# A change to a kernel

A Trainium2 kernel in raw Bass. Each change is traced through the code before it is run; then its result is given, and at the end why.

## The inputs

The reference program's inputs, by name, type and shape:

~~~text
x: float32 [5000, 128]
src: int32 [85000]
dst: int32 [85000]
L0_gnn_W: float32 [128, 128]
L0_gnn_b: float32 [128]
L1_gnn_W_edge: float32 [128, 256]
L1_gnn_W_node: float32 [128, 128]
L1_gnn_b_node: float32 [128]
L2_gnn_W1: float32 [128, 128]
L2_gnn_a_src1: float32 [16, 8]
L2_gnn_a_dst1: float32 [16, 8]
L2_gnn_b1: float32 [128]
L2_gnn_W2: float32 [128, 128]
L2_gnn_a_src2: float32 [16, 8]
L2_gnn_a_dst2: float32 [16, 8]
L2_gnn_b2: float32 [128]
L3_gnn_Wq: float32 [128, 128]
L3_gnn_bq: float32 [128]
L3_gnn_Wk: float32 [128, 128]
L3_gnn_bk: float32 [128]
L3_gnn_Wv: float32 [128, 128]
L3_gnn_bv: float32 [128]
L3_gnn_Wskip: float32 [128, 128]
L3_gnn_bskip: float32 [128]
~~~

## The kernel

This version passes the check below. Parts that the changes do not touch are left out, as marked.

~~~python
from contextlib import ExitStack
import concourse.bass as bass
from concourse import mybir
F32 = mybir.dt.float32
BF16 = mybir.dt.bfloat16
I32 = mybir.dt.int32
ALU = mybir.AluOpType
ACT = mybir.ActivationFunctionType
AX = mybir.AxisListType
P = 128
G = 8
RING = 4
H = 2
SLOTS = 8
# ... lines 15 to 17 left out
SOFTMAX_EPS = 1e-16
class Count:
    def __init__(self, sem, per=1, by=1):
        self.sem, self.per, self.by, self.base = sem, per, by, 0
    def __call__(self, r, k=None):
        return self.sem, (r * self.per + (self.per if k is None else k + 1)) * self.by + self.base
    def close(self, rounds):
        self.base += rounds * self.per * self.by
class Place:
    def __init__(self, i, k, g, n):
        self.i, self.k, self.g, self.n = i, k, g, n
        self.q = k % 2
    def plus(self, d):
        at = self.k + d
# ... lines 32 to 34 left out
def sweep(eng, n, turn, early=0, late=0):
# ... lines 36 to 44 left out
def program(nc, x, src, dst, w0, b0, w_edge, w_node, b_node, w1, as1, ad1, b1, w2, as2, ad2, b2,
            wq, bq, wk, bk, wv, bv, wskip, bskip, out):
    N, D = x.shape
    E = src.shape[0]
    T = -(-E // P)
    NB = -(-N // P)
    NP = NB * P
    STEPS = T + NB - 1
    NG = -(-STEPS // G)
    SC = -(-(NG * G) // P)
    SP_ = SC * P
    FULL, REST = N // P, N % P
    UNITS = NB // H
    HEADS1, HEADS3 = as1.shape[0], 2
    Q_SCALE = float(D // HEADS3) ** -0.5
    DH = D + HEADS1
    PLACES, STRIDE, BANK = 9, 170, 512
# ... lines 62 to 70 left out
    ctx = ExitStack()
    with ctx:
        def sb(name, shape, dt=F32):
            return ctx.enter_context(nc.sbuf_tensor(name, shape, dt))
        def sem(name):
            return ctx.enter_context(nc.semaphore(name))
        X = sb("X", [P, NB, D])
        acc = sb("acc", [P, NB + G, DH])
        nodeQ = sb("nodeQ", [P, NB, D])
        nodeD = sb("nodeD", [P, NB, 3, HEADS1], BF16)
        nodeMS = sb("nodeMS", [P, NB, 2, HEADS1])
        nodeS, nodeM = nodeMS[:, :, 0, :], nodeMS[:, :, 1, :]
# ... lines 83 to 93 left out
        ident = sb("ident", [P, P])
# ... lines 95 to 99 left out
        consts = sb("consts", [P, 4, 1])
        moments = sb("moments", [P, SLOTS, H, 8])
        wbuf = sb("wbuf", [P, 3, 4 * D])
        bias = sb("bias", [P, 8, D])
        srcI = sb("srcI", [P, RING, G], I32)
        O = sb("O", [P, 2, G, P])
        Ob = sb("Ob", [P, RING, G, P], BF16)
        Ot = sb("Ot", [P, RING, G, P], BF16)
        Ot32 = sb("Ot32", [P, 2, G, P])
        V = sb("V", [P, 2, G, DH])
# ... lines 110 to 123 left out
        newM2 = sb("newM2", [P, 2, G, HEADS1], BF16)
        diff = sb("diff", [P, 2, HEADS1])
        resc = sb("resc", [P, 2, HEADS1])
# ... lines 127 to 134 stand in the diff
        def wide(ap, n):
            return ap.unsqueeze(len(ap.shape)).to_broadcast([*ap.shape, n])
        def heads(ap, h):
            return ap.rearrange("p g (h c) -> p g h c", h=h)
# ... lines 139 to 144 left out
        def loaded(eng, which, table, g, n, most, of=None):
# ... lines 146 to 150 left out
        index, staged, onehot, onehot32, turned, onehotT, turned32, toedge, prodded, logit, logitT, segmax, segT, flagged, lastmaxed, \
            lastmax1ed, lastmax2ed, nmax, pens, tmaxed, resets, carried, forward, newMed, newM1ed, newM2ed, drop, rescale, noted, counted, \
            maxedge, belowed, bound, factor, weight, values, emptied, sums, scaled, added = credited = [
                Count(sem(name)) for name in (
# ... lines 155 to 158 left out
        noted.per = G
        ring_rows = [Count(sem(f"rows{r}"), 1, 16 * G) for r in range(RING)]
        ring_hot = [Count(sem(f"hot{r}"), 1, 16) for r in range(RING)]
# ... lines 162 to 179 stand in the diff
        work = nodeQ[:, :, :].rearrange("p b f -> p (b f)")
        vsb = work[:, 0:1024]
        row = [work[0:1, k * 1024:(k + 1) * 1024] for k in range(2, 5)]
        flatA = psA[:, :, :].rearrange("p g w -> p (g w)")
        vall = [psD[:, :, :].rearrange("p a b -> p (a b)")]
        psN = flatA[:, 0:1024].rearrange("p (a e) -> p a e", e=P)
        sidx_i = sb("sidx_i", [P, SC], I32)
        sidx = sb("sidx", [P, 5, SC])
# ... lines 188 to 194 stand in the diff
        flatG = GT[:, :, :, :].rearrange("p r g w -> p (r g w)")
        rows = [flatG[:, i * SP_:(i + 1) * SP_].rearrange("p (c e) -> p c e", c=SC) for i in range(6)]
        assert 6 * SP_ <= RING * G * 2 * D and T <= 1024 and SP_ <= 1024
        W0, WEA, WEB, WN, W1R, W2R, WQR, WKR, WVR, WSR = range(10)
        WT0, WTE, WTN = wbuf[:, 0, 0:D], wbuf[:, 0, D:3 * D], wbuf[:, 0, 3 * D:4 * D]
        WG = [wbuf[:, 1, 0:D + 2 * HEADS1], wbuf[:, 1, 2 * D:3 * D + 2 * HEADS1]]
        WX = wbuf[:, 2, :]
        e_rows = dst_pad.rearrange("(t e) -> t e", e=P)
        s_rows = src_pad.rearrange("(t e) -> t e", e=P)
        with nc.Block() as block:
            @block.sync
            def _(eng):
                eng.dma_start(dst_pad[0:E].rearrange("(a n) -> a n", a=8), dst.rearrange("(a n) -> a n", a=8))\
                   .then_inc(load_sem, 16)
                eng.dma_start(src_pad[0:E].rearrange("(a n) -> a n", a=8), src.rearrange("(a n) -> a n", a=8))\
                   .then_inc(load_sem, 16)
                eng.dma_start(X[:, 0:FULL, :], x[0:FULL * P, :].rearrange("(b p) f -> p b f", p=P)).then_inc(load_sem, 16)
                eng.wait_ge(c_sem, 3)
                eng.dma_start(X[0:REST, FULL, :], x[FULL * P:N, :]).then_inc(load_sem, 16)
                eng.dma_start(dst_pad[E:(T + 1) * P].rearrange("(a k n) -> a k n", a=1, k=2),
                              padrow[:, :, 0:((T + 1) * P - E) // 2]).then_inc(load_sem, 16)
                eng.dma_start(src_pad[E:(T + 1) * P].rearrange("(a k n) -> a k n", a=1, k=2),
                              zrow[:, :, 0:((T + 1) * P - E) // 2]).then_inc(load_sem, 16)
# ... lines 218 to 227 stand in the diff
                for c in credited:
                    c.base = RING * c.per
                    eng.sem_inc(c.sem, c.base)
                eng.memset(zrow, 0).then_inc(c_sem, 1)
                eng.memset(padrow, 2 * NP).then_inc(c_sem, 1)
                eng.memset(X[:, FULL, :], 0.0).then_inc(c_sem, 1)
                eng.memset(ident[:, :], 0.0).then_inc(c_sem, 1)
# ... lines 235 to 238 left out
                eng.affine_select(out=ident[:, :], in_=ident[:, :], compare_op=ALU.not_equal, fill=1.0,
                                  base=0, pattern=[[-1, P]], channel_multiplier=1).then_inc(c_sem, 1)
                eng.affine_select(out=hmask[:, :], in_=hmask[:, :], compare_op=ALU.is_ge, fill=0.0,
                                  base=0, pattern=[[-(D // HEADS1), HEADS1]], channel_multiplier=1).then_inc(c_sem, 1)
                eng.wait_ge(c_sem, 11)
                eng.affine_select(out=hmask[:, :], in_=hmask[:, :], compare_op=ALU.is_ge, fill=0.0,
                                  base=D // HEADS1 - 1, pattern=[[D // HEADS1, HEADS1]],
# ... lines 246 to 250 left out
            def _(eng):
# ... lines 252 to 274 left out
        with nc.Block() as block:
            @block.vector
            def _(eng):
                count = 0
                def do(op, *a, **k):
                    nonlocal count
                    if count:
                        eng.wait_ge(prepared, count)
                    op(*a, **k).then_inc(prepared, 1)
                    count += 1
# ... lines 285 to 302 left out
                for k, slot in enumerate((W1R, W2R)):
                    do(eng.tensor_copy, WG[k][:, 0:D], wraw[:, slot, :])
                for k, slot in enumerate((WKR, WVR, WQR, WSR)):
                    do(eng.tensor_copy, WX[:, k * D:(k + 1) * D], wraw[:, slot, :])
# ... lines 307 to 312 stand in the diff
                eng.wait_ge(fetched, 16 * 2 * SC)
# ... lines 314 to 405 left out
        banks = [psA[:, 2 * r:2 * r + 2, :] for r in range(4)] + [
# ... lines 407 to 414 left out
        class Home:
            def __init__(self, Y, YT, front, back):
                self.Y, self.YT, self.front, self.back = Y, YT, front, back
        slots = [slice(r * H, (r + 1) * H) for r in range(SLOTS)]
        turned_hots = Ot32[:, :, :, :].rearrange("p q g e -> p (q g) e")
# ... lines 420 to 425 stand in the diff
                r = u % SLOTS
                mine = slots[r]
# ... lines 428 to 434 left out
            def at(self, t):
                return t[:, self.u * H:(self.u + 1) * H, :]
        def units(last):
            for t in range(2 * UNITS - 1 + last):
                yield unit_at(t, usual)
# ... lines 440 to 443 left out
        def bias_row(k, width=1):
            return bias[:, k:k + width, :].rearrange("p k f -> p (k f)").unsqueeze(1).to_broadcast([P, H, width * D])
        def slot_free(eng, n, c):
            if n.u >= SLOTS:
                eng.wait_ge(*c(n.u - SLOTS))
# ... lines 449 to 451 left out
        def row_slot_free(eng, n):
            if n.u >= SLOTS:
                eng.wait_ge(*stored[n.u % SLOTS](n.u // SLOTS - 1))
        def flip_y(eng, n, c):
            for g in range(H):
                ins = eng.transpose(n.turned[:, g, :], n.Y[:, g, :], ident[:, :])
            ins.then_inc(c.sem, 1)
        def product(eng, n, w, c):
            for g in range(H):
                ins = eng.matmul(n.ps[:, g, 0:w.shape[1]], n.YT[:, g, :], w, start=True, stop=True)
            ins.then_inc(c.sem, 1)
        def store_rows(eng, n, table, of, after):
            eng.wait_ge(*after(n.u))
            eng.dma_start(n.at(table.rearrange("(b p) f -> p b f", p=P)), of[:, :, 0:table.shape[1]])\
               .then_inc(stored[n.u % SLOTS].sem, 16)
        def store_nodes(eng, u, table):
            n = Unit(u)
            eng.wait_ge(*kept(u))
            to = n.at(table.rearrange("(b p) f -> p b f", p=P))
            eng.dma_start(to[:, :, 0:D], n.at(selfX)).then_inc(rows_stored.sem, 16)
            eng.dma_start(to[:, :, D:DH], n.at(nodeS)).then_inc(rows_stored.sem, 16)
# ... lines 473 to 475 left out
        def close_stored():
            for r in range(SLOTS):
                stored[r].close(len(range(r, UNITS, SLOTS)))
# ... lines 479 to 486 left out
        def norm_root(eng, n):
            eng.wait_ge(*aggregated(n.u))
            eng.activation(n.st[2][:, 0:H].unsqueeze(2), n.moments[:, :, 1:2], ACT.Sqrt, bias=consts[:, 3, :]).then_inc(root.sem, 1)
        def norm_scale(eng, n):
            eng.wait_ge(*root(n.u))
            eng.reciprocal(n.st[1][:, 0:H], n.st[2][:, 0:H]).then_inc(inverse.sem, 1)
            eng.wait_ge(*inverse(n.u))
            eng.scalar_tensor_tensor(out=n.st[0][:, 0:H].unsqueeze(2), in0=n.moments[:, :, 0:1], scalar=-1.0,
                                     in1=n.st[1][:, 0:H].unsqueeze(2), op0=ALU.mult, op1=ALU.mult).then_inc(shifted.sem, 1)
        def norm_relu(eng, n):
            eng.wait_ge(*shifted(n.u))
            for g in range(H):
                ins = eng.activation(n.Y[:, g, :], X[:, n.u * H + g, :], ACT.Relu, bias=n.st[0][:, g:g + 1],
                                     scale=n.st[1][:, g:g + 1])
            ins.then_inc(normed.sem, 1)
        norm_counts = (stats, aggregated, root, inverse, shifted, normed)
        def copy_turned(eng, n, after, c):
            eng.wait_ge(*after(n.u))
            eng.copy(n.YT, n.turned).then_inc(c.sem, 1)
        def close(counts, rounds):
            for c in counts:
                c.close(rounds)
# ... lines 509 to 511 left out
                def _(eng):
                    for unit in units(3):
                        if n := unit(0):
                            slot_free(eng, n, normed)
                            norm_moments(eng, n)
                        if n := unit(2):
                            norm_scale(eng, n)
# ... lines 519 to 527 left out
                def _(eng):
                    for u in range(UNITS):
                        n = Unit(u)
                        store_rows(eng, n, table, n.Y, normed)
# ... lines 532 to 555 left out
            def __init__(self, table):
                self.table = table
# ... lines 558 to 598 left out
            def sync(self, eng):
                for u in range(UNITS):
                    n = Unit(u, self.home)
                    store_rows(eng, n, self.table, n.Y, kept)
            def over(self):
                close(self.counts, UNITS)
                close((own, shared), NB // G)
                close_stored()
        class MlpToGat:
            home, last, per_turn = in_mlp_pass, 7, 4
            counts = (made, biased, xnew, *norm_counts, flip2, lhs2, made2, kept)
            def __init__(self, table):
                self.table = table
# ... lines 612 to 648 left out
            def sync(self, eng):
                for u in range(UNITS):
                    store_nodes(eng, u, self.table)
            def over(self):
                close(self.counts, UNITS)
                close((own, shared), NB // G)
                rows_stored.close(2 * UNITS)
# ... lines 656 to 664 left out
        def gat_rows(eng, n):
            eng.wait_ge(*made2(n.u))
            eng.copy(n.at(nodeMS[:, :, :, :].rearrange("p b k h -> p b (k h)")), n.ps[:, :, D:D + 2 * HEADS1])
            eng.copy(n.at(selfX), n.ps[:, :, 0:D]).then_inc(kept.sem, 1)
        gat_counts = (flip2, lhs2, made2, kept)
        def weighted_mean(eng, n, h, op, eps):
            c = D // h
            of = n.at(acc)[:, :, 0:D + h].rearrange("p g (h c) -> p g h c", h=h)
            den = n.st[0][:, 0:H * h].rearrange("p (g h) -> p g h", h=h)
            eng.tensor_scalar(den.unsqueeze(3), of[:, :, :, c:c + 1], eps, None, op).then_inc(own.sem, 1)
            eng.wait_ge(*own(n.u))
            eng.reciprocal(den, den).then_inc(denom.sem, 1)
            eng.wait_ge(*denom(n.u))
# ... lines 678 to 846 stand in the diff
                eng.wait_ge(*release(p.g - RING))
# ... lines 848 to 863 left out
        def rows_to_edges(eng, p, b, half=None):
# ... lines 865 to 882 left out
        def add_to_x(eng, c):
            for q in range(4):
                part = X[:, q * NB // 4:(q + 1) * NB // 4, :]
# ... lines 886 to 918 left out
                def _(eng):
                    fetch_groups(eng, NG, table, sums)
# ... lines 921 to 1009 left out
        def mlp_pass(table, phase):
            with nc.Block() as block:
                @block.gpsimd
                def _(eng):
                    fetch_groups(eng, NG, table, prodded)
                @block.sync
                def _(eng):
                    sweep(eng, NG, lambda p: load_hots(eng, p, (onehot32,), (turned32,)))
                    phase.sync(eng)
# ... lines 1019 to 1038 left out
                def _(eng):
# ... lines 1040 to 1055 left out
                def _(eng):
                    def turn(p):
# ... lines 1058 to 1070 left out
                        begin_units(eng, phase, phase.tensor, p, 1)
                    sweep(eng, NG, turn, early=1)
                    rest_of_units(eng, phase, phase.tensor)
# ... lines 1074 to 1080 stand in the diff
            f0 = 0 if gat else D
            flatT = psT[:, :, :].rearrange("p g e -> p (g e)").bitcast(F32)
            logT, segR = flatT[0:HG, 0:P], flatT[:, P:P + HG]
            maxima = psS[:, 0:G * (h + 1)].rearrange("p (g w) -> p g w", g=G)
# ... lines 1085 to 1092 stand in the diff
                return ap.rearrange("p (h g) -> p h g", g=G)
            def act_stage(eng, p):
                b = loaded(eng, "staged", blk, p.g, G, NB - 1)
                if isinstance(p.g, int) and p.g == 0:
                    eng.wait_ge(*parted(0))
# ... lines 1098 to 1113 left out
            def act_note(eng, p):
# ... lines 1115 to 1117 left out
                for j in range(G):
                    if j:
                        eng.wait_ge(*noted(p.g, j - 1))
                    else:
                        eng.wait_ge(*noted(p.g - 1))
                    apart(eng)
                    eng.copy(at_block(nodeM, b[j], h), by_step(newM[:, p.q, 0:HG])[:, :, j]).then_inc(noted.sem, 1)
            def act_rescale(eng, p):
                eng.wait_ge(*drop(p.g))
# ... lines 1127 to 1135 stand in the diff
                eng.activation(factors, by_head(below[:, p.q, 0:HG]), ACT.Exp).then_inc(factor.sem, 1)
                eng.wait_ge(*sums(p.g - 2))
                v = V[:, p.q, :, 0:VW].rearrange("p g (h c) -> p g h c", h=h)
                eng.activation(v[:, :, :, C:C + 1], by_head(below[:, p.q, 0:HG]).unsqueeze(3), ACT.Exp).then_inc(weight.sem, 1)
# ... lines 1140 to 1176 left out
            def pe_sums(eng, p, off):
                eng.wait_ge(*values(p.g))
                eng.wait_ge(*weight(p.g))
                eng.wait_ge(*onehot32(p.g))
# ... lines 1181 to 1187 stand in the diff
                rest = shares
                eng.tensor_copy(nodeD[:, :, 0, :], top(nodeM)).then_inc(parted.sem, 1)
                eng.tensor_tensor(rest, nodeM, top(nodeM), ALU.subtract).then_inc(parted.sem, 1)
                eng.wait_ge(*parted(0, 1))
                eng.tensor_copy(nodeD[:, :, 1, :], top(rest)).then_inc(parted.sem, 1)
                eng.tensor_tensor(nodeD[:, :, 2, :], rest, top(rest), ALU.subtract).then_inc(parted.sem, 1)
                eng.tensor_tensor(nodeS, nodeS, nodeM, ALU.add).then_inc(parted.sem, 1)
# ... lines 1195 to 1220 left out
            def dve_lastmax(eng, p):
# ... lines 1222 to 1224 left out
                of, rest = lastmax[:, p.q, :, 0:h], lastmax1[:, p.q, :, 0:h]
# ... lines 1226 to 1277 left out
            def dve_add(eng, p):
# ... lines 1279 to 1281 left out
                eng.wait_ge(*added(p.g - 1))
                eng.tensor_tensor(a, a, wide(resc[:, p.q, 0:h], C + 1), ALU.mult).then_inc(scaled.sem, 1)
# ... lines 1284 to 1294 stand in the diff
                        load_hots(eng, p, (nmax, onehot32), (toedge if gat else turned32, maxedge))
                        eng.wait_ge(*segmax(p.g - RING))
                        apart(eng)
# ... lines 1298 to 1303 stand in the diff
                        if p.has(RING):
# ... lines 1305 to 1315 left out
                        if p.has(0):
                            act_weight(eng, p)
                            if gat:
# ... lines 1319 to 1324 stand in the diff
                        if p.has(-2):
# ... lines 1326 to 1331 stand in the diff
                            pe_sums(eng, p.plus(-2), off)
# ... lines 1333 to 1340 left out
                        if p.has(2):
                            if gat:
                                pe_toedge(eng, p.plus(2))
# ... lines 1344 to 1354 stand in the diff
                    eng.memset(lastmax[:, :, :, h:h + 1], 0.0)
                    eng.memset(lastmax1[:, :, :, h:h + 1], 0.0)
                    def turn(p):
# ... lines 1358 to 1368 left out
                        else:
# ... lines 1370 to 1372 left out
                            if p.has(0):
# ... lines 1374 to 1381 stand in the diff
                            dve_below(eng, p)
                        if gat and p.has(1):
                            dve_lastmax(eng, p.plus(1))
                        if p.has(0):
                            dve_values(eng, p)
# ... lines 1387 to 1398 stand in the diff
        norm_phase(T0)
        with nc.Block() as block:
            @block.vector
            def _(eng):
# ... lines 1403 to 1414 stand in the diff
          "L3_gnn_bv", "L3_gnn_Wskip", "L3_gnn_bskip"]
# ... lines 1416 to 1430 left out
~~~

## The check

Each version is built for the chip and then run in the instruction-level simulator with its race detector on. The run must end, and the outputs must be finite and agree with the reference within bounds. A version can fail by a data race, a semaphore race, a deadlock, NaN or inf, wrong values, a read of memory that it has not written, or a refusal by the build. The simulator fills memory that was never written with NaN and refuses most reads of bytes that still belong to an earlier tile.

## Change 1, to the kernel above

~~~diff
--- before.py
+++ after.py
@@ -127,8 +127,9 @@
         below = sb("below", [P, 2, G * HEADS1])
         st = sb("st", [P, 3, SLOTS, H * HEADS1])
         psT = ctx.enter_context(nc.psum_tensor("psT", [P, G, P], BF16))
-        psD = ctx.enter_context(nc.psum_tensor("psD", [P, G, P], F32))
-        psS = ctx.enter_context(nc.psum_tensor("psS", [P, 512], F32))
+        psDS = ctx.enter_context(nc.psum_tensor("psDS", [P, 3 * BANK], F32))
+        psD = psDS[:, 0:2 * BANK].rearrange("p (g e) -> p g e", g=G)
+        psS = psDS[:, 2 * BANK:3 * BANK]
         psA = ctx.enter_context(nc.psum_tensor("psA", [P, G, 256], F32))
         def top(ap):
             return ap.bitcast(BF16)[..., 1::2]
@@ -162,18 +163,19 @@
         ring_hotT = [Count(sem(f"hotT{r}"), 1, 16) for r in range(RING)]
         iota_laid = sem("iota_laid")
         ring_first = [Count(sem(f"first{r}"), 1, 16) for r in range(RING)]
-        whole, whole_exp = Count(sem("whole"), 9), Count(sem("whole_exp"), 2)
+        whole, whole_exp = Count(sem("whole"), 13), Count(sem("whole_exp"), 2)
         shared, own, denom, mean, made, biased, xnew, stats, aggregated, shifted, root, \
-            inverse, normed, flip2, lhs2, made2, kept, lowered, powered, made3, skipped, noted_rows = (
+            inverse, normed, flip2, lhs2, made2, kept, lowered, powered, made3, skipped, noted_rows, own_row = (
                 Count(sem(name)) for name in (
                     "shared", "own", "denom", "mean", "made", "biased", "xnew", "stats",
                     "aggregated", "shifted", "root", "inverse", "normed", "flip2", "lhs2", "made2",
-                    "kept", "lowered", "powered", "made3", "skipped", "noted_rows"))
+                    "kept", "lowered", "powered", "made3", "skipped", "noted_rows", "own_row"))
+        raised = Count(sem("raised"))
         stored = [Count(sem(f"stored{r}"), 1, 16) for r in range(SLOTS)]
         out_sem = sem("out_stored")
         leaned = Count(sem("leaned"), 4)
         rows_stored = Count(sem("rows_stored"), 1, 16)
-        restarted, parted = Count(sem("restarted")), Count(sem("parted"), 6)
+        restarted, parted, queried = Count(sem("restarted")), Count(sem("parted"), 6), Count(sem("queried"), 4)
         load_sem, c_sem = sem("load"), sem("const")
         zrow, padrow = (acc[0:1, 2 * k:2 * k + 2, 0:P].bitcast(I32) for k in range(2))
         rowi = [t[0:1, :, :].rearrange("p g e -> p (g e)").bitcast(I32) for t in (O[:, 0], O[:, 1])]
@@ -188,7 +190,7 @@
         tb_i = sb("tb_i", [P, 2, SC], I32)
         iota_i = sb("iota_i", [P, P], I32)
         hmask = sb("hmask", [P, HEADS1])
-        acol = sb("acol", [P, 4])
+        acol = sb("acol", [P, 6])
         adiag = sb("adiag", [P, 4, HEADS1])
         ones_row = sb("ones_row", [1, P])
         wraw = V[:, :, :, :].rearrange("p a g e -> p (a g e)")[:, 0:10 * D].rearrange("p (k f) -> p k f", f=D)
@@ -218,10 +220,11 @@
                 for slot, w in ((W0, w0), (WEA, w_edge[:, 0:D]), (WEB, w_edge[:, D:2 * D]), (WN, w_node), (W1R, w1),
                                 (W2R, w2), (WQR, wq), (WKR, wk), (WVR, wv), (WSR, wskip)):
                     eng.dma_start(wraw[:, slot, :], w).then_inc(load_sem, 16)
-                for k, b in enumerate((b0, b_node, b1, b2, bk, bv, bq, bskip)):
+                for k, b in ((0, b0), (1, b_node), (3, b2), (4, bk), (5, bv), (6, bq), (7, bskip)):
                     eng.dma_start(bias[:, k, :], b.rearrange("(a f) -> a f", a=1).to_broadcast([P, D])).then_inc(load_sem, 16)
                 for k, a in enumerate((as1, ad1, as2, ad2)):
                     eng.dma_start(acol[:, k:k + 1], a.rearrange("h (c o) -> (h c) o", o=1)).then_inc(load_sem, 16)
+                eng.dma_start(acol[:, 4:5], b1.rearrange("(f o) -> f o", o=1)).then_inc(load_sem, 16)
                 eng.wait_ge(load_sem, 16 * 28)
             @block.gpsimd
             def _(eng):
@@ -307,6 +310,7 @@
                 do(eng.tensor_scalar, bias[:, 6, :], bias[:, 6, :], Q_SCALE, None, ALU.mult)
                 do(eng.memset, acc[:, NB:NB + G, :], 0.0)
                 do(eng.memset, deg[:, :], 0.0)
+                do(eng.tensor_scalar, acol[:, 5:6], acol[:, 4:5], -1.0, None, ALU.mult)
                 eng.wait_ge(weights_turned, 2)
                 for k in range(2):
                     do(eng.tensor_copy, WG[k][:, D:D + 2 * HEADS1], psS[:, 64 * k:64 * k + 2 * HEADS1])
@@ -420,6 +424,8 @@
         beside_rows = [[GT[:, r // 2, r % 2 * 4 + 2 * k:r % 2 * 4 + 2 * k + H, D:2 * D] for r in range(SLOTS)] for k in range(2)]
         usual = Home([Ys[:, s, :] for s in slots], [YTs[:, s, :] for s in slots], banks, banks)
         in_sum_pass = Home([Y2s[:, s, :] for s in slots], [turned_hots[:, s, :] for s in slots], banks[3:4], banks[4:6])
+        in_dot_pass = Home([Ot32[:, 0, s, :] for s in slots[0:G // H]] + [Ot32[:, 1, s, :] for s in slots[0:G // H]],
+                           [None] * SLOTS, [None], [banks[0]])
         in_mlp_pass = Home(*beside_rows, [banks[2], banks[6]], [banks[3], banks[7]])
         class Unit:
             def __init__(self, u, home=usual):
@@ -678,169 +684,200 @@
             eng.tensor_tensor(heads(n.Y, h), of[:, :, :, 0:c], wide(den, c), ALU.mult).then_inc(mean.sem, 1)
         shares = prod[:, :, :].rearrange("p g e -> p (g e)")[:, 0:NB * HEADS1].rearrange("p (b h) -> p b h", b=NB)
         sums_of_weights = acc[:, 0:NB, :].rearrange("p b (h c) -> p b h c", h=HEADS1)[:, :, :, D // HEADS1:]
-        def self_shares_1(eng):
+        def shares_1(eng):
+            eng.wait_ge(*noted(NG - 1))
             eng.tensor_tensor(shares, nodeM, nodeS, ALU.max).then_inc(whole.sem, 1)
             eng.wait_ge(*whole(0, 0))
             eng.tensor_tensor(nodeM, nodeM, shares, ALU.subtract).then_inc(whole.sem, 1)
             eng.tensor_tensor(nodeS, nodeS, shares, ALU.subtract).then_inc(whole.sem, 1)
-        def self_shares_exp(eng):
+        def shares_exp(eng):
             eng.wait_ge(*whole(0, 1))
             eng.activation(nodeM, nodeM, ACT.Exp).then_inc(whole_exp.sem, 1)
             eng.wait_ge(*whole(0, 2))
             eng.activation(nodeS, nodeS, ACT.Exp).then_inc(whole_exp.sem, 1)
-        def self_shares_2(eng):
+        LAST_BLOCK = (NG - 1) * G - (T - 1)
+        def shares_2(eng, part):
+            blocks = (slice(0, LAST_BLOCK), slice(LAST_BLOCK, NB))[part]
+            s, m, own_s, w = (t[:, blocks, :] for t in (shares, nodeM, nodeS, sums_of_weights))
+            k = 3 + 5 * part
             eng.wait_ge(*whole(0, 2))
             eng.wait_ge(*whole_exp(0, 0))
-            eng.tensor_tensor(shares.unsqueeze(3), sums_of_weights, nodeM.unsqueeze(3), ALU.mult).then_inc(whole.sem, 1)
-            eng.wait_ge(*whole(0, 3))
+            eng.tensor_tensor(s.unsqueeze(3), w, m.unsqueeze(3), ALU.mult).then_inc(whole.sem, 1)
+            eng.wait_ge(*whole(0, k))
             eng.wait_ge(*whole_exp(0, 1))
-            eng.tensor_tensor(shares, shares, nodeS, ALU.add).then_inc(whole.sem, 1)
-            eng.wait_ge(*whole(0, 4))
-            eng.tensor_scalar(shares, shares, SOFTMAX_EPS, None, ALU.add).then_inc(whole.sem, 1)
-            eng.wait_ge(*whole(0, 5))
-            eng.reciprocal(shares, shares).then_inc(whole.sem, 1)
-            eng.wait_ge(*whole(0, 6))
-            eng.tensor_tensor(nodeM, nodeM, shares, ALU.mult).then_inc(whole.sem, 1)
-            eng.tensor_tensor(nodeS, nodeS, shares, ALU.mult).then_inc(whole.sem, 1)
-            eng.wait_ge(*whole(0, 8))
-        def self_and_sums(eng, n):
+            eng.scalar_tensor_tensor(out=s, in0=s, scalar=SOFTMAX_EPS, in1=own_s, op0=ALU.add, op1=ALU.add).then_inc(whole.sem, 1)
+            eng.wait_ge(*whole(0, k + 1))
+            eng.reciprocal(s, s).then_inc(whole.sem, 1)
+            eng.wait_ge(*whole(0, k + 2))
+            eng.tensor_tensor(m, m, s, ALU.mult).then_inc(whole.sem, 1)
+            eng.tensor_tensor(own_s, own_s, s, ALU.mult).then_inc(whole.sem, 1)
+            eng.wait_ge(*whole(0, k + 4))
+        def weighed_sums(eng, n):
             c = D // HEADS1
             of = n.at(acc)[:, :, 0:DH].rearrange("p g (h c) -> p g h c", h=HEADS1)
-            eng.tensor_tensor(heads(n.Y, HEADS1), of[:, :, :, 0:c], wide(n.at(nodeM), c), ALU.mult).then_inc(own.sem, 1)
+            eng.tensor_tensor(heads(n.Y, HEADS1), of[:, :, :, 0:c], wide(n.at(nodeM), c), ALU.mult).then_inc(mean.sem, 1)
+        def weighed_self(eng, n):
+            c = D // HEADS1
             eng.tensor_tensor(heads(n.Y2, HEADS1), heads(n.at(selfX), HEADS1), wide(n.at(nodeS), c), ALU.mult)\
-               .then_inc(denom.sem, 1)
-            eng.wait_ge(*denom(n.u))
-            eng.tensor_tensor(n.Y, n.Y, n.Y2, ALU.add).then_inc(mean.sem, 1)
-        def plus_row(eng, n, k):
-            eng.wait_ge(*mean(n.u))
-            eng.tensor_tensor(n.Y, n.Y, bias_row(k), ALU.add).then_inc(biased.sem, 1)
-        def gat_to_gat(table):
-            with nc.Block() as block:
-                @block.vector
-                def _(eng):
-                    self_shares_1(eng)
-                    self_shares_2(eng)
-                    for unit in units(8):
-                        if n := unit(0):
-                            slot_free(eng, n, flip2)
-                            self_and_sums(eng, n)
-                            plus_row(eng, n, 2)
-                            eng.wait_ge(*biased(n.u))
-                            eng.tensor_scalar(n.Y2, n.Y, 0.0, None, ALU.min).then_inc(lowered.sem, 1)
-                        if n := unit(4):
-                            eng.wait_ge(*powered(n.u))
-                            eng.scalar_tensor_tensor(out=n.Y, in0=n.Y2, scalar=-1.0, in1=n.Y, op0=ALU.add,
-                                                     op1=ALU.max).then_inc(normed.sem, 1)
-                @block.scalar
-                def _(eng):
-                    self_shares_exp(eng)
-                    for unit in units(8):
-                        if n := unit(2):
-                            eng.wait_ge(*lowered(n.u))
-                            eng.activation(n.Y2, n.Y2, ACT.Exp).then_inc(powered.sem, 1)
-                        if n := unit(6):
-                            copy_turned(eng, n, flip2, lhs2)
-                        if n := unit(8):
-                            gat_rows(eng, n)
-                @block.tensor
-                def _(eng):
-                    for unit in units(8):
-                        if n := unit(6):
-                            slot_free(eng, n, kept)
-                            eng.wait_ge(*normed(n.u))
-                            flip_y(eng, n, flip2)
-                        if n := unit(8):
-                            eng.wait_ge(*lhs2(n.u))
-                            product(eng, n, WG[1], made2)
-                @block.sync
-                def _(eng):
-                    for u in range(UNITS):
-                        store_nodes(eng, u, table)
-            close((whole, whole_exp), 1)
-            close((own, denom, mean, biased, lowered, powered, normed, *gat_counts), UNITS)
-            rows_stored.close(2 * UNITS)
-        def gat_to_dot(table):
-            with nc.Block() as block:
-                @block.vector
-                def _(eng):
-                    self_shares_1(eng)
-                    self_shares_2(eng)
-                    for unit in units(8):
-                        if n := unit(0):
-                            slot_free(eng, n, flip2)
-                            self_and_sums(eng, n)
-                            eng.wait_ge(leaned.sem, leaned.base)
-                            eng.wait_ge(*mean(n.u))
-                            eng.tensor_tensor(n.at(X), n.at(X), n.Y, ALU.add).then_inc(xnew.sem, 1)
-                        if n := unit(1):
-                            eng.wait_ge(*xnew(n.u))
-                            norm_moments(eng, n)
-                        if n := unit(2):
-                            norm_scale(eng, n)
-                        if n := unit(6):
-                            row_slot_free(eng, n)
-                            eng.wait_ge(*made2(n.u))
-                            eng.tensor_tensor(n.R, n.ps, bias_row(4, 2), ALU.add).then_inc(kept.sem, 1)
-                        if n := unit(8):
-                            eng.wait_ge(*made3(n.u))
-                            eng.scalar_tensor_tensor(out=n.at(nodeQ), in0=n.ps[:, :, 0:D], scalar=Q_SCALE, in1=bias_row(6),
-                                                     op0=ALU.mult, op1=ALU.add).then_inc(lowered.sem, 1)
-                            eng.tensor_tensor(n.at(X), n.ps[:, :, D:2 * D], n.at(X), ALU.add).then_inc(skipped.sem, 1)
-                @block.scalar
-                def _(eng):
-                    self_shares_exp(eng)
-                    for unit in units(8):
-                        if n := unit(1):
-                            norm_root(eng, n)
-                        if n := unit(2):
-                            norm_relu(eng, n)
-                        if n := unit(4):
-                            copy_turned(eng, n, flip2, lhs2)
-                @block.tensor
-                def _(eng):
-                    for unit in units(8):
-                        if n := unit(4):
-                            slot_free(eng, n, lowered)
-                            slot_free(eng, n, skipped)
-                            eng.wait_ge(*normed(n.u))
-                            flip_y(eng, n, flip2)
-                        if n := unit(5):
-                            eng.wait_ge(*lhs2(n.u))
-                            product(eng, n, WX[:, 0:2 * D], made2)
-                        if n := unit(7):
-                            eng.wait_ge(*kept(n.u))
-                            product(eng, n, WX[:, 2 * D:4 * D], made3)
-                @block.sync
-                def _(eng):
-                    for u in range(UNITS):
-                        n = Unit(u)
-                        store_rows(eng, n, table, n.R, kept)
-            close((whole, whole_exp), 1)
-            close((own, denom, mean, xnew, *norm_counts, flip2, lhs2, made2, kept, made3, lowered, skipped), UNITS)
-            close_stored()
-        def dot_to_out():
-            with nc.Block() as block:
-                @block.vector
-                def _(eng):
-                    for u in range(UNITS):
-                        n = Unit(u)
-                        if not u:
-                            eng.wait_ge(leaned.sem, leaned.base)
-                        slot_free(eng, n, xnew)
-                        weighted_mean(eng, n, HEADS3, ALU.max, SOFTMAX_EPS)
+               .then_inc(own_row.sem, 1)
+        class GatToGat:
+            counts = (mean, own_row, flip2, powered, lowered, lhs2, made2, kept)
+            def __init__(self, table):
+                self.table = table
+            def vector_1(self, eng):
+                shares_1(eng)
+            def vector_2(self, eng):
+                shares_2(eng, 0)
+            def vector(self, eng):
+                shares_2(eng, 1)
+                for unit in units(8):
+                    if n := unit(5):
+                        slot_free(eng, n, made2)
+                        eng.wait_ge(*powered(n.u))
+                        eng.tensor_scalar(n.Y2, n.Y2, -1.0, None, ALU.add).then_inc(lowered.sem, 1)
+                        eng.wait_ge(*lowered(n.u))
+                        eng.scalar_tensor_tensor(out=n.YT, in0=n.turned, scalar=acol[:, 4:5], in1=n.Y2, op0=ALU.add,
+                                                 op1=ALU.max).then_inc(lhs2.sem, 1)
+                    if n := unit(0):
+                        slot_free(eng, n, flip2)
+                        weighed_sums(eng, n)
+                        slot_free(eng, n, lhs2)
+                        weighed_self(eng, n)
+            def gpsimd(self, eng):
+                pass
+            def scalar(self, eng):
+                shares_exp(eng)
+                for unit in units(8):
+                    if n := unit(8):
+                        gat_rows(eng, n)
+                    if n := unit(3):
+                        eng.wait_ge(*flip2(n.u))
+                        eng.activation(n.Y2, n.turned, ACT.Relu, bias=acol[:, 5:6], scale=-1.0).then_inc(raised.sem, 1)
+                        eng.wait_ge(*raised(n.u))
+                        eng.activation(n.Y2, n.Y2, ACT.Exp, scale=-1.0).then_inc(powered.sem, 1)
+            def tensor(self, eng):
+                for unit in units(8):
+                    if n := unit(6):
+                        eng.wait_ge(*lhs2(n.u))
+                        product(eng, n, WG[1], made2)
+                    if n := unit(2):
+                        slot_free(eng, n, kept)
                         eng.wait_ge(*mean(n.u))
+                        eng.wait_ge(*own_row(n.u))
+                        for g in range(H):
+                            eng.matmul(n.turned[:, g, :], n.Y[:, g, :], ident[:, :], start=True, stop=False)
+                            ins = eng.matmul(n.turned[:, g, :], n.Y2[:, g, :], ident[:, :], start=False, stop=True)
+                        ins.then_inc(flip2.sem, 1)
+            def sync(self, eng):
+                for u in range(UNITS):
+                    store_nodes(eng, u, self.table)
+            def over(self):
+                close((whole, whole_exp), 1)
+                close((raised, *self.counts), UNITS)
+                rows_stored.close(2 * UNITS)
+        class GatToDot:
+            counts = (mean, own_row, biased, xnew, *norm_counts, flip2, lhs2, made2, kept, made3, lowered, skipped)
+            def __init__(self, table):
+                self.table = table
+            def vector_1(self, eng):
+                shares_1(eng)
+            def vector_2(self, eng):
+                shares_2(eng, 0)
+            def vector(self, eng):
+                shares_2(eng, 1)
+                for unit in units(8):
+                    if n := unit(0):
+                        slot_free(eng, n, flip2)
+                        weighed_sums(eng, n)
+                        weighed_self(eng, n)
+                        eng.wait_ge(*mean(n.u))
+                        eng.wait_ge(*own_row(n.u))
+                        eng.tensor_tensor(n.Y, n.Y, n.Y2, ALU.add).then_inc(biased.sem, 1)
+                        eng.wait_ge(*biased(n.u))
+                        eng.wait_ge(leaned.sem, leaned.base)
                         eng.tensor_tensor(n.at(X), n.at(X), n.Y, ALU.add).then_inc(xnew.sem, 1)
-                @block.sync
-                def _(eng):
-                    whole_rows = out[0:FULL * P, :].rearrange("(b p) f -> p b f", p=P)
-                    for u in range(UNITS - 1):
-                        eng.wait_ge(*xnew(u))
-                        eng.dma_start(whole_rows[:, u * H:(u + 1) * H, :], X[:, u * H:(u + 1) * H, :]).then_inc(out_sem, 16)
-                    eng.wait_ge(*xnew(UNITS - 1))
-                    eng.dma_start(whole_rows[:, (UNITS - 1) * H:FULL, :], X[:, (UNITS - 1) * H:FULL, :]).then_inc(out_sem, 16)
-                    eng.dma_start(out[FULL * P:N, :], X[0:REST, FULL, :]).then_inc(out_sem, 16)
-                    eng.wait_ge(out_sem, 16 * (UNITS + 1))
-            close((own, denom, mean, xnew), UNITS)
+                    if n := unit(1):
+                        eng.wait_ge(*xnew(n.u))
+                        norm_moments(eng, n)
+                    if n := unit(2):
+                        norm_scale(eng, n)
+                    if n := unit(6):
+                        row_slot_free(eng, n)
+                        eng.wait_ge(*made2(n.u))
+                        eng.tensor_tensor(n.R, n.ps, bias_row(4, 2), ALU.add).then_inc(kept.sem, 1)
+                    if n := unit(8):
+                        eng.wait_ge(*lowered(n.u))
+                        eng.tensor_tensor(n.at(X), n.ps[:, :, D:2 * D], n.at(X), ALU.add).then_inc(skipped.sem, 1)
+            def gpsimd(self, eng):
+                pass
+            def scalar(self, eng):
+                shares_exp(eng)
+                for unit in units(8):
+                    if n := unit(1):
+                        norm_root(eng, n)
+                    if n := unit(2):
+                        norm_relu(eng, n)
+                    if n := unit(4):
+                        copy_turned(eng, n, flip2, lhs2)
+                    if n := unit(8):
+                        eng.wait_ge(*made3(n.u))
+                        eng.activation(n.at(nodeQ), n.ps[:, :, 0:D], ACT.Copy, scale=Q_SCALE).then_inc(lowered.sem, 1)
+            def tensor(self, eng):
+                for unit in units(8):
+                    if n := unit(4):
+                        slot_free(eng, n, lowered)
+                        slot_free(eng, n, skipped)
+                        eng.wait_ge(*normed(n.u))
+                        flip_y(eng, n, flip2)
+                    if n := unit(5):
+                        eng.wait_ge(*lhs2(n.u))
+                        product(eng, n, WX[:, 0:2 * D], made2)
+                    if n := unit(7):
+                        eng.wait_ge(*kept(n.u))
+                        product(eng, n, WX[:, 2 * D:4 * D], made3)
+            def sync(self, eng):
+                for u in range(UNITS):
+                    n = Unit(u)
+                    store_rows(eng, n, self.table, n.R, kept)
+            def over(self):
+                close((whole, whole_exp), 1)
+                close(self.counts, UNITS)
+                close_stored()
+        class DotToOut:
+            counts = (own, denom, mean, xnew)
+            EARLY = 4
+            def unit(self, eng, u):
+                n = Unit(u, in_dot_pass)
+                slot_free(eng, n, xnew)
+                weighted_mean(eng, n, HEADS3, ALU.max, SOFTMAX_EPS)
+                eng.wait_ge(*mean(n.u))
+                eng.wait_ge(leaned.sem, leaned.base)
+                eng.tensor_tensor(n.at(X), n.at(X), n.Y, ALU.add).then_inc(xnew.sem, 1)
+            def vector_1(self, eng):
+                pass
+            def vector_2(self, eng):
+                for u in range(self.EARLY):
+                    self.unit(eng, u)
+            def vector(self, eng):
+                for u in range(self.EARLY, UNITS):
+                    self.unit(eng, u)
+            def gpsimd(self, eng):
+                pass
+            def scalar(self, eng):
+                pass
+            def tensor(self, eng):
+                pass
+            def sync(self, eng):
+                whole_rows = out[0:FULL * P, :].rearrange("(b p) f -> p b f", p=P)
+                for u in range(UNITS - 1):
+                    eng.wait_ge(*xnew(u))
+                    eng.dma_start(whole_rows[:, u * H:(u + 1) * H, :], X[:, u * H:(u + 1) * H, :]).then_inc(out_sem, 16)
+                eng.wait_ge(*xnew(UNITS - 1))
+                eng.dma_start(whole_rows[:, (UNITS - 1) * H:FULL, :], X[:, (UNITS - 1) * H:FULL, :]).then_inc(out_sem, 16)
+                eng.dma_start(out[FULL * P:N, :], X[0:REST, FULL, :]).then_inc(out_sem, 16)
+                eng.wait_ge(out_sem, 16 * (UNITS + 1))
+            def over(self):
+                close(self.counts, UNITS)
         def fetch_groups(eng, n, table, release):
             tables_stored(eng)
             def turn(p):
@@ -1074,7 +1111,7 @@
             close((index, onehot32, turned32, toedge, prodded, values, sums, added), NG)
             rows_closed(NG)
             phase.over()
-        def softmax_pass(kind, table, h, to_x=None):
+        def softmax_pass(kind, table, h, phase, to_x=None):
             gat = kind == "gat"
             HG, C = h * G, D // h
             VW = D + h
@@ -1085,8 +1122,11 @@
             edge_max = psS[:, 256:256 + HG].rearrange("p (g h) -> p g h", g=G)
             dst_logits = psD[:, :, :].rearrange("p g e -> p (g e)")[:, 0:HG].rearrange("p (g h) -> p g h", g=G)
             factors = flatA[:, 3 * BANK:3 * BANK + HG].rearrange("p (g h) -> p g h", g=G)
-            places = flatA[:, 0:3 * BANK].rearrange("p (m e) -> p m e", e=BANK)[:, :, 0:3 * STRIDE]\
-                .rearrange("p m (n w) -> p m n w", w=STRIDE)[:, :, :, 0:VW]
+            sums_at, last_sums_at = flatA[:, 0:3 * BANK], psDS[:, :]
+            places, last_places = (t.rearrange("p (m e) -> p m e", e=BANK)[:, :, 0:3 * STRIDE]
+                                   .rearrange("p m (n w) -> p m n w", w=STRIDE)[:, :, :, 0:VW] for t in (sums_at, last_sums_at))
+            def is_last(p):
+                return isinstance(p.g, int) and p.g == NG - 1
             def by_head(ap):
                 return ap.rearrange("p (g h) -> p g h", g=G)
             def by_step(ap):
@@ -1127,9 +1167,14 @@
                 eng.wait_ge(*scaled(p.g - 2))
                 eng.activation(resc[:, p.q, 0:h], diff[:, p.q, 0:h], ACT.Exp).then_inc(rescale.sem, 1)
             def act_empty(eng, p):
-                eng.wait_ge(*added(p.g - 1))
+                if is_last(p):
+                    eng.wait_ge(*prodded(p.g))
+                    eng.wait_ge(*belowed(p.g))
+                else:
+                    eng.wait_ge(*added(p.g - 1))
                 apart(eng)
-                eng.copy(places, consts[:, 0:1, :].unsqueeze(1).to_broadcast([P, 3, 3, VW])).then_inc(emptied.sem, 1)
+                eng.copy(last_places if is_last(p) else places, consts[:, 0:1, :].unsqueeze(1).to_broadcast([P, 3, 3, VW]))\
+                   .then_inc(emptied.sem, 1)
             def act_weight(eng, p):
                 eng.wait_ge(*bound(p.g))
                 eng.wait_ge(*values(p.g - 1))
@@ -1181,7 +1226,8 @@
                 eng.wait_ge(*emptied(p.g))
                 apart(eng)
                 for j in range(G):
-                    ins = eng.matmul(flatA[:, bass.ds(off[j], VW)], O[:, p.q, j, :], V[:, p.q, j, 0:VW], start=False,
+                    to = (last_sums_at if is_last(p) else sums_at)[:, bass.ds(off[j], VW)]
+                    ins = eng.matmul(to, O[:, p.q, j, :], V[:, p.q, j, 0:VW], start=False,
                                      stop=j == G - 1, skip_group_check=True)
                 ins.then_inc(sums.sem, 1)
             def dve_parts(eng):
@@ -1284,11 +1330,12 @@
                 eng.wait_ge(*sums(p.g))
                 eng.wait_ge(*scaled(p.g))
                 to = acc[:, bass.ds(b[0], PLACES), 0:VW].rearrange("p (m n) w -> p m n w", n=3)
-                eng.tensor_tensor(to, to, places, ALU.add).then_inc(added.sem, 1)
+                eng.tensor_tensor(to, to, last_places if is_last(p) else places, ALU.add).then_inc(added.sem, 1)
             with nc.Block() as block:
                 @block.gpsimd
                 def _(eng):
                     fetch_groups(eng, NG, table, values)
+                    phase.gpsimd(eng)
                 @block.sync
                 def _(eng):
                     def turn(p):
@@ -1298,6 +1345,7 @@
                         eng.dma_start(first[0:HG, p.k, :], first_drams[h][bass.ds(p.g * HG, HG), :])\
                            .then_inc(ring_first[p.k].sem, 16)
                     sweep(eng, NG, turn)
+                    phase.sync(eng)
                 @block.scalar
                 def _(eng):
                     def turn(p):
@@ -1319,6 +1367,7 @@
                                 act_note(eng, p)
                             act_onehot32(eng, p)
                     sweep(eng, NG, turn, early=RING, late=1)
+                    phase.scalar(eng)
                 @block.tensor
                 def _(eng):
                     def turn(p):
@@ -1326,6 +1375,8 @@
                             off = pe_places(eng, p.plus(-2))
                         if not gat and p.has(2):
                             b = loaded(eng, "blocks", blk, p.g + 2, G, NB - 1)
+                            if isinstance(p.g, int) and p.g == -2:
+                                eng.wait_ge(*queried(0))
                         if p.has(0):
                             pe_maxima(eng, p)
                         if p.has(-2):
@@ -1344,11 +1395,17 @@
                             else:
                                 rows_to_edges(eng, p.plus(2), b, 1)
                     sweep(eng, NG, turn, early=2, late=2)
+                    phase.tensor(eng)
                 @block.vector
                 def _(eng):
                     tables_stored(eng)
                     if gat:
                         dve_parts(eng)
+                    else:
+                        for q in range(4):
+                            part = nodeQ[:, q * NB // 4:(q + 1) * NB // 4, :]
+                            eng.tensor_tensor(part, part, bias[:, 6:7, :].to_broadcast([P, NB // 4, D]), ALU.add)\
+                               .then_inc(queried.sem, 1)
                     restart(eng)
                     if to_x is not None:
                         add_to_x(eng, to_x)
@@ -1374,8 +1431,13 @@
                                 dve_pen(eng, p)
                                 dve_tmax(eng, p)
                                 dve_max(eng, p)
+                        after_all = isinstance(p.g, int) and p.g == NG
+                        if after_all:
+                            phase.vector_1(eng)
                         if p.has(-2):
                             dve_add(eng, p.plus(-2))
+                        if after_all:
+                            phase.vector_2(eng)
                         if p.has(1):
                             dve_segmax(eng, p.plus(1))
                         if p.has(0):
@@ -1387,12 +1449,13 @@
                         if not gat and p.has(1):
                             dve_lastmax(eng, p.plus(1))
                     sweep(eng, NG, turn, early=2, late=2)
+                    phase.vector(eng)
             close((index, onehot32, toedge, prodded, logit, logitT, segmax, segT, flagged, lastmaxed,
                    lastmax1ed, lastmax2ed, nmax, pens, tmaxed, resets, carried, forward, newMed, newM1ed, newM2ed, drop, rescale,
                    maxedge, belowed, bound, factor, weight, values, emptied, sums, scaled, added, *([staged, noted] if gat else [turned32])), NG)
             rows_closed(NG)
-            if gat:
-                parted.close(1)
+            phase.over()
+            (parted if gat else queried).close(1)
             for k in range(RING):
                 ring_first[k].close(len(range(k, NG, RING)))
         T0, T1, T2, T3, T4 = tables
@@ -1403,12 +1466,9 @@
                 eng.wait_ge(first_stored, 16 * (HEADS1 + HEADS3))
         sum_pass(T0, SumToMlp(T1))
         mlp_pass(T1, MlpToGat(T2))
-        softmax_pass("gat", T2, HEADS1)
-        gat_to_gat(T3)
-        softmax_pass("gat", T3, HEADS1, to_x=3)
-        gat_to_dot(T4)
-        softmax_pass("dot", T4, HEADS3, to_x=7)
-        dot_to_out()
+        softmax_pass("gat", T2, HEADS1, GatToGat(T3))
+        softmax_pass("gat", T3, HEADS1, GatToDot(T4), to_x=3)
+        softmax_pass("dot", T4, HEADS3, DotToOut(), to_x=7)
 INPUTS = ["x", "src", "dst", "L0_gnn_W", "L0_gnn_b", "L1_gnn_W_edge", "L1_gnn_W_node", "L1_gnn_b_node",
           "L2_gnn_W1", "L2_gnn_a_src1", "L2_gnn_a_dst1", "L2_gnn_b1", "L2_gnn_W2", "L2_gnn_a_src2",
           "L2_gnn_a_dst2", "L2_gnn_b2", "L3_gnn_Wq", "L3_gnn_bq", "L3_gnn_Wk", "L3_gnn_bk", "L3_gnn_Wv",
~~~

### Trace

1. Hunks in order.
- PSUM: `psD` (two banks) and `psS` (one bank) become views of one tensor `psDS`, three banks.
- Counts: `whole` goes from 9 to 13 per round. New counts are `own_row`, `raised` and `queried` (4 per round).
- Constants: `acol` grows to 6 columns. `b1` moves from `bias` row 2 to `acol[:, 4:5]`, with its negation in column 5.
- New `Home` `in_dot_pass`, with Y in `Ot32`.
- The three node phases become classes. `shares_2` is split by block into parts 0 and 1.
- `softmax_pass` takes `phase`. The last group's sums go to `last_sums_at` in `psDS`, and `act_empty` has a special case for it.
- The q bias is added to `nodeQ` inside the dot pass, guarded by `queried`.
- The vector queue calls `phase.vector_1` and `phase.vector_2` at `p.g == NG` around `dve_add(NG-2)`, and `phase.vector` after the sweep.
- The old separate Blocks for the phases are gone.

2. Load counts. The b loop now issues 7 DMAs and `b1` adds one, so 8 as before, and `wait_ge(load_sem, 16 * 28)` still matches. `acol[:, 5:6]` is written through `do`, which chains on `prepared`. `bias` row 2 is no longer written. Its printed reader, `plus_row(eng, n, 2)`, is removed. Closed.

3. PSUM layout. Three banks of 512 fp32 hold `psD` (8×128 = 1024 columns) and `psS` (512), the same total as before. `last_places` uses 3×170 = 510 of 512 columns per bank, so each slot stays within its bank.

4. `whole` values. `shares_1` posts 3. Part 0 uses k = 3: its first instruction brings the value to 4, and `whole(0, 3)` asks for 4. Then 5, 6 and 8 are reached, and `whole(0, 7)` asks for 8. Part 1 uses k = 8: its first instruction brings it to 9 = `whole(0, 8)`, and it ends at 13. `Count(..., 13)` agrees.

5. ELU arithmetic. `Relu(-u - b1)` gives max(-z, 0), `Exp` with scale -1 gives exp(min(z, 0)), then -1 is added, then max(u + b1, that). This is ELU in transposed layout, where b1 is per partition. The two accumulating matmuls per g use start=True then start=False back to back, so no other group's start falls between them. Values are sound. The tensor operand in PSUM is one (`n.turned`), which VectorE allows.

6. q bias. The old code computed scale·q + bias row 6. Now ScalarE writes scale·q, and the dot pass adds row 6 in four parts, each posting `queried`. PE waits `queried(0)` = 4 at `p.g == -2`, which is its first lookahead turn. Closed, as far as the printed lines go.

7. Deadlock question: does `vector_2` block DVE at turn NG on something that needs later DVE work? `shares_2(eng, 0)` waits `whole_exp(0, 0)`, posted by `shares_exp` after ScalarE's sweep. ScalarE's last `act_empty` now waits `prodded(NG-1)` and `belowed(NG-1)`, not `added(NG-2)`. `act_rescale(NG-1)` waits `scaled(NG-3)`, and `act_weight(NG-1)` waits `sums(NG-3)`, `values(NG-2)` and `bound(NG-1)`. All of these precede `vector_2` on DVE. PE's sums(NG-2) needs values, weight and emptied of NG-2, with emptied(NG-2) on `added(NG-3)`. No cycle appears.

8. Last group's PSUM. ScalarE zeroes `psDS` after `prodded` and `belowed` of the last group. PE's `start=False` sums then either add onto zero or overwrite, which agree. The readers of maxima in `psS` before `belowed` are in lines left out; no fault is shown.

9. Vector queue around `dve_add`. The removed Blocks gave the node phases a boundary after every sweep. What now orders the accumulator `acc`? At turn NG:
`eng.tensor_tensor(to, to, last_places if is_last(p) else places, ALU.add).then_inc(added.sem, 1)` for group NG-2 writes `acc[:, b[0]:b[0]+9]`. Next comes `phase.vector_2`, whose first data instruction is
`eng.tensor_tensor(s.unsqueeze(3), w, m.unsqueeze(3), ALU.mult)`, with `w` a slice of `sums_of_weights`, so `acc[:, 0:LAST_BLOCK]`. Its waits are `whole(0, 2)` and `whole_exp(0, 0)`. The first was posted by DVE before the add. The second comes from ScalarE, whose printed waits no longer include `added(NG-2)`. `b[0]` of group NG-2 is at runtime and may lie below `LAST_BLOCK`.

10. The end of the sweep is stricter. At turn NG+1 the vector queue issues `dve_add(NG-1)` into `acc`. The calls after it in the turn are under has(1), has(0) and so on, which are false. Then `phase.vector` starts with `shares_2(eng, 1)`, reading `acc` blocks from `LAST_BLOCK` to NB. The last group's blocks start at or above `LAST_BLOCK`, so the bytes overlap for certain. The waits are again `whole(0, 2)` and `whole_exp(0, 0)`, neither posted after the add; `added(NG-1)` is never waited on. ScalarE cannot carry it either, since nothing printed there waits `added(NG-1)`.

11. Does queue order close it? The Trainium skill's VectorE page says the DRAIN does not make a same-engine read-after-write safe, and that a semaphore or one intervening op removes the stale read; no op stands between here. The kernel otherwise puts a wait between dependent DVE ops, for instance `eng.wait_ge(*added(p.g - 1))` before `scaled`, and `eng.wait_ge(*whole(0, k))`. The body of `sweep` is left out, so a wait at its end cannot be read; its signature carries no count such as `added`.

12. The dot pass repeats it. `vector_2` calls `self.unit(eng, 0)`, and `weighted_mean` reads `of[:, :, :, c:c + 1]` of `acc` after `dve_add(NG-2)` without a wait. `vector` at u = 4 does so after `dve_add(NG-1)`. The blocks of early units may or may not meet the add, but the tail units read blocks it wrote.

13. Remaining places. `Ot32` for `in_dot_pass` gives 4 slots per half, 8 in all. At turn NG, PE's reads of the turned hots for NG-1 precede `prodded(NG-1)`, on which the finished DVE work rests. `raised` closes with the others, and `queried.close(1)` runs once, in the dot pass. `shares` lies in `prod`.

14. Weighing. Counts, arithmetic and layout hold. The uncovered access is the read of `acc` by `shares_2`, first reachable in the first gat pass at part 0 and certain to overlap at part 1. It is an unordered read after a write on VectorE, which the race detector should report before wrong values can be compared. The forecast is a data race; the doubt lies in the hidden body of `sweep` and in how strictly the detector treats one engine's queue.

Verdict before the run: it fails with a data race (chance of passing: 27 in 100).

### Result

The version failed with a data race.

~~~text
RaceCondition: Single-core race (core 0)
READ(acc) without proper synchronization with prior op WRITE(acc) which is DVE instruction #2701, but this READ is only synchronized with DVE instructions through #2700.
Prior Instruction I-14118 : DVE TensorTensor wait:S[scaled]>=92 out=[dt.float32@acc_set:R[DVE_tmp_14114][[6912, 128], [1, 1296]]] in=[dt.float32@acc_set:R[DVE_tmp_14114][[6912, 128], [1, 1296]], dt.float32@psDS_set:[[1536, 128], [512, 3], [170, 3], [1, 144]]] op=AluOpType.add  update:S[added]++1
Current Instruction I-14121 : DVE TensorTensor wait:S[whole_exp]>=1 out=[dt.float32@prod_set+512:[[1024, 128], [1, 128]]] in=[dt.float32@acc_set+4616:[[6912, 128], [9, 128]], dt.float32@nodeMS_set+1040:[[1280, 128], [32, 8], [1, 16]]] op=AluOpType.mult  update:S[whole]++1
~~~

## Trying a fix

Step 10 found it: #2701 is `dve_add(NG-1)` reading `psDS`; I-14121 reads `acc` from 4616 = 32·144 + 8, block 32, so `shares_2(eng, 1)`, waiting only `whole_exp`. Part 0 and the dot units (steps 9, 12) need `added` too; waiting before each reader keeps the overlap.

~~~diff
--- before.py
+++ after.py
@@ -701,4 +701,5 @@
             s, m, own_s, w = (t[:, blocks, :] for t in (shares, nodeM, nodeS, sums_of_weights))
             k = 3 + 5 * part
+            eng.wait_ge(*added(NG - 2 + part))
             eng.wait_ge(*whole(0, 2))
             eng.wait_ge(*whole_exp(0, 0))
@@ -857,7 +858,9 @@
                 pass
             def vector_2(self, eng):
+                eng.wait_ge(*added(NG - 2))
                 for u in range(self.EARLY):
                     self.unit(eng, u)
             def vector(self, eng):
+                eng.wait_ge(*added(NG - 1))
                 for u in range(self.EARLY, UNITS):
                     self.unit(eng, u)
~~~

Each wait names the last add already issued on the same queue, so it cannot deadlock, and `added` is closed only after the Block. PE's first unit waits `mean`, so it too follows both adds. No count or space total changes. The risk is a second fault hidden so far, likely in the dot pass, where the last group's emptying of `psDS` or the storage shared by merged phases rests on left-out lines. Chance of passing: 77 in 100.

The patched version passed the check.

The pass bears out the cause for `shares_2(eng, 1)`, and the patch cures it; nothing ran on a chip. The try's "the dot units (steps 9, 12) need `added` too" is false: units 0 to 4 read blocks 0 to 9, the adds start at 24 or above, and `own(4)` covers later units. Those waits only add order. "PE's first unit waits `mean`" holds in `GatToGat`; `GatToDot` waits `normed`. No hunk ran alone.

## Why change 1 failed

The rule that decides the case is the one the race detector applies: a read on the VectorE queue needs a wait that covers the same queue's earlier write of the same bytes, or an explicit drain or a Block boundary between the two. The Trainium skill's VectorE page agrees that the DRAIN does not make a same-engine read-after-write safe. Before the change the shares ran in a separate `nc.Block()`, whose boundary followed the adds.

Chip harm is unclear. The page measured stale data in a writer's last columns. If the last group starts at block 32 or above, its ninth block is 40 or above, outside the blocks read. Not run on a chip.

The trace in hindsight. The forecast before the run was right. Step 10 decided it, and step 11 supplied the rule.

Step 7 is false in "All of these precede `vector_2` on DVE": `sums` is posted by `pe_sums` on the tensor queue. The patched version's pass settles that no deadlock follows.

Step 12 is false in "The dot pass repeats it". By the `LAST_BLOCK` arithmetic, group NG-2 starts at block 24 or above, while the four early units read blocks 0 to 7. Unit 4 reads blocks 8 and 9, and its `own` wait follows the last add, so the tail units are covered.

Step 9's part-0 pair was not reported. A window that starts at block 24 to 31 would meet it, and the wait in `shares_2` guards it. Steps 8, 11 and 13 rested partly on left-out lines.

To carry over. When work that stood in its own Block is moved behind a loop on the same VectorE queue, check that each read of bytes that the loop's last write touched follows a wait that covers that write, or an explicit drain. The wait may be on the count that the write posts, on the count of a later VectorE compute instruction, or on a count that another engine posts after such a wait. A count posted before the write, or by another engine that never waited for it, directly or through other engines' counts, does not serve. A read of other bytes needs no such wait.
